# A change to a kernel

A Trainium2 kernel in raw Bass. Each change is traced through the code before it is run; then its result is given, and at the end why.

## The inputs

From the reference program:

~~~python
kernel_name = 'mk_decoder_preln_d1_seqx_r4_1216a4'
~~~

The reference program's inputs, by name, type and shape:

~~~text
x: float32 [4, 1024, 256]
ctx_1024: float32 [4, 77, 256]
L0_attn_Wq: float32 [256, 256]
L0_attn_bq: float32 [256]
L0_attn_Wk: float32 [256, 256]
L0_attn_bk: float32 [256]
L0_attn_Wv: float32 [256, 256]
L0_attn_bv: float32 [256]
L0_attn_Wo: float32 [256, 256]
L0_attn_bo: float32 [256]
L0_attn_orf: float32 [64, 16]
L0_xattn_Wq: float32 [256, 256]
L0_xattn_bq: float32 [256]
L0_xattn_Wk: float32 [256, 256]
L0_xattn_bk: float32 [256]
L0_xattn_Wv: float32 [256, 256]
L0_xattn_bv: float32 [256]
L0_xattn_Wo: float32 [256, 256]
L0_xattn_bo: float32 [256]
L0_ffn_gate_w: float32 [16, 256]
L0_ffn_w_gate_up: float32 [16, 256, 256]
L0_ffn_w_down: float32 [16, 128, 256]
L0_ffn_shared_w_gate: float32 [704, 256]
L0_ffn_shared_w_up: float32 [704, 256]
L0_ffn_shared_w_down: float32 [256, 704]
L0_ffn_shared_gate_w: float32 [1, 256]
~~~

## The kernel

This version passes the check below. Parts that the changes do not touch are left out, as marked.

~~~python
from contextlib import ExitStack
import concourse.bass as bass
from concourse import mybir
F32 = mybir.dt.float32
I32 = mybir.dt.int32
ALU = mybir.AluOpType
ACT = mybir.ActivationFunctionType
AX_X = mybir.AxisListType.X
P = 128
B, L, D = 4, 1024, 256
H, DK, M = 16, 16, 64
SKV = 77
E, FF, SFF = 16, 128, 704
T = B * L // P
TPC = 4
CH = T // TPC
CT = TPC * P
KD = D // P
HV = H * (DK + 1)
HV2 = 2 * (DK + 1)
PAIRS = H // 2
SF = [P] * (SFF // P) + ([SFF % P] if SFF % P else [])
NF = len(SF)
SW = (NF - 1) * P
assert 2 * SF[-1] == P
CB = 5
ST = (2 * T * P + E * (P - 1)) // P
ST = -(-ST // 8) * 8
EW = KD * 2 * FF + D
KEPS = 1e-6
LN_EPS = 1e-5
NCONST = 9
NLATE = 4
def wait(eng, sem, value):
    if not (isinstance(value, int) and value <= 0):
        eng.wait_ge(sem, value)
def decoder_layer(nc, x, ctxT, wqT, bq, wkT, bk, wvT, bv, woT, bo, orfT,
                  xwq, xbq, xwkT, xbk, xwvT, xbv, xwoT, xbo,
                  gwT, wgu, wdn, sgT, suT, sdT, ident_d, tri_d, normblk_d, desc16_d, iota_d, out):
    slots_x = nc.dram_tensor("slots_x", (ST * P, D), F32, kind="Internal").ap()
    slots_y = nc.dram_tensor("slots_y", (ST * P, D), F32, kind="Internal").ap()
    with ExitStack() as ctx:
        def sb(name, shape, dt=F32):
            return ctx.enter_context(nc.sbuf_tensor(name, shape, dt))[tuple(slice(None) for _ in shape)]
        def sem(name):
            return ctx.enter_context(nc.semaphore(name))
        def bank(name):
            return ctx.enter_context(nc.psum_tensor(name, [P, 512], F32))
        X = sb("X", [P, T, D])
        XT = sb("XT", [P, KD, T * P])
        XN3 = sb("XN3", [P, T * D])
        ARENA = sb("ARENA", [P, 12288])
        WA = sb("WA", [P, 4, KD, D])
        XWO = sb("XWO", [P, KD, D])
        VP = sb("VP", [P, B, D])
        GK = sb("GK", [P, KD, B * SKV])
        GQ = sb("GQ", [P, B * SKV])
        KVN = sb("KVN", [P, 2, B * HV])
        SG = sb("SG", [P, KD, SW])
        SU = sb("SU", [P, KD, SW])
        SGU = sb("SGU", [P, KD, P])
        SD = sb("SD", [P, NF, D])
        GW = sb("GW", [P, KD, E + 1])
        R = sb("R", [P, 4 * M])
        IDENT = sb("IDENT", [P, P])
        TRI = sb("TRI", [P, P])
        ONES = sb("ONES", [P, P])
        EPS = sb("EPS", [P, P])
        BQK = sb("BQK", [P, 2, KD])
        XB = sb("XB", [P, 3, KD])
        BVR = sb("BVR", [P, D])
        BOR = sb("BOR", [P, D])
        XBOR = sb("XBOR", [P, D])
        HALF = sb("HALF", [P, 4])
        DEN = sb("DEN", [P, TPC, H])
        REC = sb("REC", [P, TPC, H])
        SMX = sb("SMX", [P, 3, TPC])
        SOFT = sb("SOFT", [P, 3, TPC * SKV])
        PROBT = sb("PROBT", [P, CT])
        LOG = sb("LOG", [P, T, E + 1])
        RW = sb("RW", [P, 2, T])
        SIG = sb("SIG", [P, T])
        SLOT = sb("SLOT", [P, 2, T], I32)
        EID = sb("EID", [P, ST], I32)
        SMALL = sb("SMALL", [P, 12, T])
        DESC = sb("DESC", [P, E])
        IOTA = sb("IOTA", [P, ST])
        lnbuf = [[sb(f"ln{n}_{w}", [P, TPC] + s) for w, s in (("st", [6]), ("mv", [2]), ("ve", []), ("rstd", []))]
                 for n in range(3)]
        KDT = ARENA[:, 0:4096].rearrange("p (b q n) -> p b q n", b=2, q=4)
        QPHI = ARENA[:, 4096:8192].rearrange("p (i n) -> p i n", i=8)
        XBQ = ARENA[:, 11264:11264 + KD * P].rearrange("p (k n) -> p k n", k=KD)
# ... lines 93 to 95 left out
        XN = ARENA[:, 8192:9216].rearrange("p (j d) -> p j d", j=TPC)
        X2T = ARENA[:, 9216:10240].rearrange("p (h n) -> p h n", h=KD)
        AT = ARENA[:, 10240:11264].rearrange("p (h n) -> p h n", h=KD)
        ATT = ARENA[:, 11264:12288].rearrange("p (j d) -> p j d", j=TPC)
        WEXP = ARENA.rearrange("p (e n) -> p e n", e=E)
        VEXT = XN3[:, 0:8 * HV].rearrange("p (b j n) -> p b j n", b=2, j=TPC)
        KPHI = XN3[:, 2176:4224].rearrange("p (b n) -> p b n", b=2)
        n0 = 4224
        CTXT = XN3[:, n0:n0 + 616].rearrange("p (h n) -> p h n", h=KD)
        KT = XN3[:, n0 + 616:n0 + 1232].rearrange("p (h n) -> p h n", h=KD)
        VT = XN3[:, n0 + 1232:n0 + 1848].rearrange("p (h n) -> p h n", h=KD)
        XWQ, XWK, XWV = (XN3[:, n0 + 1848 + 512 * i:n0 + 2360 + 512 * i].rearrange("p (h n) -> p h n", h=KD)
                         for i in range(3))
        VSUM = XN3[:, 7608:7608 + HV]
        XN3T = XN3[:, :].rearrange("p (t d) -> p t d", t=T)
        ZERO = ARENA[:, 4096:6144]
        KVX = KVN[:, 0, :].rearrange("p (b n) -> p b n", b=B)
        NB = KVN[:, 1, :].rearrange("p (b n) -> p b n", b=B)
        HT = [KVN[:, i // 2, 512 * (i % 2):512 * (i % 2) + 512] for i in range(3)]
        SDIF, PEXP, PROB = (SOFT[:, i, :].rearrange("p (j n) -> p j n", j=TPC) for i in range(3))
        WQ, WK, WV, WO = (WA[:, i] for i in range(4))
        spare = WA[:, 1:3].rearrange("p w k n -> p (w k n)")
        KVXB = spare[:, 0:HV]
        GKB = spare[:, 272:272 + KD * 80].rearrange("p (k n) -> p k n", k=KD)
        GQB = spare[:, 432:432 + SKV]
        VPB = spare[:, 512:512 + D]
        SIL = [WA[:, i].rearrange("p k n -> p (k n)") for i in (0, 3)]
        TMP = [ARENA[:, 4096 + 512 * i:4608 + 512 * i] for i in range(5)]
        CUM = [ARENA[:, 6656 + 768 * i:7424 + 768 * i].rearrange("p (t e) -> p t e", e=E) for i in range(2)]
        GE = ARENA[:, 0:ST * E].rearrange("p (s e) -> p s e", e=E)
        XE = XN3[:, 0:1024].rearrange("p (b d) -> p b d", b=4)
        XET = XN3[:, 1024:1536].rearrange("p (b d) -> p b d", b=2)
        ESIL = XN3[:, 1536:1792].rearrange("p (b d) -> p b d", b=2)
        HE = XN3[:, 1792:2048].rearrange("p (b d) -> p b d", b=2)
        HET = XN3[:, 2048:2304].rearrange("p (b d) -> p b d", b=2)
        YE = XN3[:, 2304:3328].rearrange("p (b d) -> p b d", b=4)
        YG = XN3[:, 4096:8192].rearrange("p (b d) -> p b d", b=16)
        pT = [bank("pT0"), bank("pT1")]
        pK = [bank("pK0"), bank("pK1")]
        pF = [bank("pF0"), bank("pF1")]
        pO = [bank("pO0"), bank("pO1")]
        pN = [pK[0], pK[1], pO[0], pO[1]]
        pS = pT[1][:, 0:TPC * 80].rearrange("p (j n) -> p j n", j=TPC)
        pR = pT[0][:, 0:TPC * 32].rearrange("p (j n) -> p j n", j=TPC)
# ... lines 140 to 153 left out
        xbq_rdy = sem("xbq_rdy")
        ln = [[sem(f"ln{n}_{w}") for w in ("st", "mv", "ve", "rstd", "xn")] for n in range(3)]
        xt_save = [sem(f"xt_save{i}") for i in range(2)]
        t1_ps, t1_a, t1_d = sem("t1_ps"), sem("t1_a"), sem("t1_d")
# ... lines 158 to 166 left out
        qf_ps, q_exp = sem("qf_ps"), sem("q_exp")
        kvx_in, xat_in = sem("kvx_in"), sem("xat_in")
        n_ps, n_add, n_rec, att_rdy = sem("n_ps"), sem("n_add"), sem("n_rec"), sem("att_rdy")
        at_ps, at_a, at_d = sem("at_ps"), sem("at_a"), sem("at_d")
        wo_ps, x1 = sem("wo_ps"), sem("x1")
        t2_ps, t2_a, t2_d = sem("t2_ps"), sem("t2_a"), sem("t2_d")
        s_ps, s_add, s_max, s_dif, s_exp, s_step, prob = (sem(n) for n in ("s_ps", "s_add", "s_max", "s_dif", "s_exp", "s_step", "prob"))
        pt_ps, pt_ev = sem("pt_ps"), sem("pt_ev")
        o_ps, x2 = sem("o_ps"), sem("x2")
        t3_ps, t3_a, t3_d = sem("t3_ps"), sem("t3_a"), sem("t3_d")
# ... lines 177 to 191 left out
        def apart(eng):
            eng.sem_inc(passed, 1)
        def tok(a, c):
            return a[bass.ds(c * CT, CT), :].rearrange("(p j) d -> p j d", j=TPC)
        def feat(a):
            return a.rearrange("(k p) n -> p k n", p=P)
        block = ctx.enter_context(nc.Block())
        @block.sync
        def _(sp):
            n = [0] * 4
            for c, s in ((0, ld_x[0]), (1, ld_x[1])):
                sp.dma_start(X[:, TPC * c:TPC * c + TPC, :], tok(x, c)).then_inc(s, 16)
                for dst, src in (((WK, wkT), (WV, wvT)) if c == 0 else ()):
                    sp.dma_start(dst, feat(src)).then_inc(ld_kv, 16)
            for dst, src in ((CTXT, feat(ctxT)), (XWK, feat(xwkT)), (XWV, feat(xwvT)), (XWQ, feat(xwq)), (XWO, feat(xwoT))):
                sp.dma_start(dst, src).then_inc(ld_ctx, 16)
            for c in range(2, CH):
                sp.dma_start(X[:, TPC * c:TPC * c + TPC, :], tok(x, c)).then_inc(ld_x[2], 16)
            for dst, src in ((WQ, wqT), (WO, woT)):
                sp.dma_start(dst, feat(src)).then_inc(ld_attn, 16)
            for dst, src in ((SG, feat(sgT)[:, :, 0:SW]), (SU, feat(suT)[:, :, 0:SW]), (GW, feat(gwT)),
                             (SGU[:, :, 0:SF[-1]], feat(sgT)[:, :, SW:SFF]), (SGU[:, :, SF[-1]:P], feat(suT)[:, :, SW:SFF]),
                             (SD[:, 0:NF - 1, :], feat(sdT[0:(NF - 1) * P, :])), (SD[0:SF[-1], NF - 1, :], sdT[(NF - 1) * P:SFF, :])):
                sp.dma_start(dst, src).then_inc(ld_ffn, 16)
            sp.wait_ge(cleared, 7)
            flat = slots_x.rearrange("(p r) d -> p (r d)", p=P)
            per = ST * D // 10
            def zero(i):
                sp.dma_start(flat[:, bass.ds(i * per, per)], ZERO[:, 0:per]).then_inc(zeroed, 16)
            def save(c, src, rdy_a, rdy_d, n, s):
                sp.wait_ge(rdy_a, n)
                sp.wait_ge(rdy_d, n)
                sp.dma_start(XT[:, :, bass.ds(c * CT, CT)], src).then_inc(s, 16)
            zero(0)
            zero(1)
            with sp.Fori(0, B) as b:
                for i in range(2):
                    save(2 * b + i, X1T[:, i], t1_a, t1_d, 2 * b + i + 1, xt_save[i])
                    zero(2 * b + i + 2)
            with sp.Fori(0, CH) as d:
                sp.wait_ge(ln[2][4], TPC * (d + 1))
                sp.dma_start(XN3T[:, bass.ds(TPC * d, TPC), :], XN3C).then_inc(xt_save[1], 16)
# ... lines 234 to 242 left out
            def load(s, k):
                wait(sp, e_t, s - 3)
                sp.dma_start(XE[:, k % 4, :], slots_x[bass.ds(s * P, P), :]).then_inc(xe_in[k % 4], 16)
            def store(s, k):
                sp.wait_ge(e_yev, s + 1)
                sp.dma_start(slots_y[bass.ds(s * P, P), :], YE[:, k % 4, :]).then_inc(ye_out[k % 4], 16)
            for s in range(8):
                load(s, s)
            with sp.Fori(1, ST // 8) as g:
                for k in range(8):
                    load(8 * g + k, k)
# ... lines 254 to 262 left out
        def _(pool):
# ... lines 264 to 268 left out
            pool.memset(KVN[:, 0, :], 0.0).then_inc(cleared, 1)
            pool.memset(ZERO, 0.0).then_inc(cleared, 1)
            def rstd(c, n):
                _, mv, ve, rs = lnbuf[n]
                _, s_mv, s_ve, s_rstd, _ = ln[n]
                pool.wait_ge(s_mv, TPC * (c + 1))
                apart(pool)
                pool.tensor_scalar(ve[:, :], mv[:, :, 1], LN_EPS, None, ALU.add).then_inc(s_ve, 1)
                pool.wait_ge(s_ve, c + 1)
                pool.tensor_tensor(rs[:, :], ve[:, :], HALF[:, :], ALU.pow).then_inc(s_rstd, 1)
            pool.wait_ge(cleared, 2)
            def values_sum(c, par):
                pool.wait_ge(v_ev, 2 * c + 2)
                wait(pool, eps_ps, c)
                apart(pool)
                pool.tensor_tensor(VSUM, VEXT[:, par, 0, :], VEXT[:, par, 1, :], ALU.add).then_inc(v_sum, 1)
                for j in range(2, TPC):
                    pool.wait_ge(v_sum, 3 * c + j - 1)
                    pool.tensor_tensor(VSUM, VSUM, VEXT[:, par, j, :], ALU.add).then_inc(v_sum, 1)
            rstd(0, 0)
            pool.wait_ge(cleared, 7)
            with pool.Fori(0, B - 1) as b:
                for i in range(2):
                    rstd(2 * b + i + 1, 0)
                    values_sum(2 * b + i, i)
            rstd(CH - 1, 0)
            values_sum(CH - 2, 0)
            values_sum(CH - 1, 1)
            pool.wait_ge(ln[0][4], TPC * CH)
            pool.wait_ge(ld_late, 16 * NLATE)
            with pool.Fori(0, CH) as c:
                xc = X[:, bass.ds(TPC * c, TPC), :]
                pool.tensor_tensor(xc, xc, BOR[:, None, :].to_broadcast((P, TPC, D)), ALU.add).then_inc(bo_in, 1)
            def attn_state(c):
                wait(pool, n_ps, TPC * c)
                apart(pool)
                pool.tensor_copy(KVXB, KVX[:, c // 2, :]).then_inc(kvx_in, 1)
            def ctx_products(d):
                wait(pool, o_ps, 2 * d)
                apart(pool)
                pool.tensor_copy(GKB[:, :, 0:SKV], GK[:, :, bass.ds((d // 2) * SKV, SKV)]).then_inc(xat_in, 1)
                pool.tensor_copy(GQB, GQ[:, bass.ds((d // 2) * SKV, SKV)]).then_inc(xat_in, 1)
                pool.tensor_copy(VPB[0:SKV, :], VP[0:SKV, d // 2, :]).then_inc(xat_in, 1)
            pool.wait_ge(nb_ev, B)
            attn_state(0)
            rstd(0, 1)
            with pool.Fori(1, CH) as c:
                attn_state(c)
                ctx_products(c - 1)
                rstd(c - 1, 2)
                rstd(c, 1)
            ctx_products(CH - 1)
            rstd(CH - 1, 2)
            pool.wait_ge(slots_rdy, 1)
            pool.wait_ge(zeroed, 160)
            pool.wait_ge(xt_save[1], 16 * (B + CH))
            for t in range(T):
                for j in range(2):
                    pool.indirect_dma_start(slots_x, bass.IndirectOffsetOnAxis(ap=SLOT[:, j, t:t + 1], axis=0),
                                            XN3T[:, t, :], None).then_inc(sc, 16)
            for k in range(4):
                pool.wait_ge(ye_out[k], 16 * (ST // 4))
            for t in range(T):
                if t >= 8:
                    pool.wait_ge(comb, t - 7)
                for j in range(2):
                    k = 2 * (t % 8) + j
                    pool.indirect_dma_start(YG[:, k, :], None, slots_y,
                                            bass.IndirectOffsetOnAxis(ap=SLOT[:, j, t:t + 1], axis=0)).then_inc(yg_in[k], 16)
        @block.scalar
        def _(act):
            with nc.allow_non_contiguous_dma(reason="a few hundred bias values"):
                for dst, src in ((IDENT[:, :], ident_d),
                                 (BQK[:, 0, :], bq.rearrange("(k p) -> p k", p=P)), (BQK[:, 1, :], bk.rearrange("(k p) -> p k", p=P)),
                                 (BVR[:, :], bv[None, :].to_broadcast((P, D))),
                                 (XB[:, 0, :], xbq.rearrange("(k p) -> p k", p=P)), (XB[:, 1, :], xbk.rearrange("(k p) -> p k", p=P)),
                                 (XB[:, 2, :], xbv.rearrange("(k p) -> p k", p=P)),
                                 (XBOR[:, :], xbo[None, :].to_broadcast((P, D)))):
                    act.dma_start(dst, src).then_inc(ld_const, 16)
                act.wait_ge(cleared, 1)
                act.dma_start(R[64:128, :], normblk_d).then_inc(ld_const, 16)
                for h in range(4):
                    act.dma_start(R[DK * h:DK * h + DK, M * h:M * h + M], orfT).then_inc(orf_in, 16)
                for dst, src in ((BOR[:, :], bo[None, :].to_broadcast((P, D))), (TRI[:, :], tri_d),
                                 (DESC[:, :], desc16_d.to_broadcast((P, E))), (IOTA[:, :], iota_d.to_broadcast((P, ST)))):
                    act.dma_start(dst, src).then_inc(ld_late, 16)
            def exp_k(c, j, par):
                for half in range(2):
                    n = TPC * c + j
                    act.wait_ge(kf_ps, 2 * n + half + 1)
                    if half == 0:
                        wait(act, kv_ps, n - 1)
                    act.activation(KPHI[:, j % 2, 512 * half:512 * half + 512], pF[half][:, :], ACT.Exp).then_inc(k_exp, 1)
            def square(c, dst, bias, ps, lin, sq, qs=range(4)):
                for q in qs:
                    if q < 2:
                        act.wait_ge(lin, 2 * c + q + 1)
                        act.activation(dst[64:128, q, :], dst[0:64, q, :], ACT.Square).then_inc(sq, 1)
                    else:
                        r = 64 * (q % 2)
                        act.wait_ge(ps, 2 * c + 2)
                        act.activation(dst[0:64, q, :], pK[1][r:r + 64, :], ACT.Identity, bias=bias[r:r + 64, 1:2])
                        act.activation(dst[64:128, q, :], pK[1][r:r + 64, :], ACT.Square, bias=bias[r:r + 64, 1:2]).then_inc(sq, 1)
            def front(c, par):
                act.wait_ge(t1_ps, 2 * c + 1)
                wait(act, xt_save[par], 16 * ((c - par) // 2))
                act.copy(X1T[:, par, 0, :], pT[0][:, :]).then_inc(t1_a, 1)
            def body1(c, d, par):
                if d is not None:
                    exp_k(d, 0, 1 - par)
                if c is not None:
                    front(c, par)
                if d is not None:
                    exp_k(d, 1, 1 - par)
                if c is not None:
                    square(c, KDT[:, par], BQK[:, 1], k_ps, k_lin, k_sq)
                if d is not None:
                    exp_k(d, 2, 1 - par)
                    exp_k(d, 3, 1 - par)
            act.wait_ge(ld_const, 16 * NCONST)
            body1(0, None, 0)
            body1(1, 0, 1)
            with act.Fori(1, B) as b:
                body1(2 * b, 2 * b - 1, 0)
                body1(2 * b + 1, 2 * b, 1)
            body1(None, CH - 1, 0)
            def exp_q(c, lo, hi):
                for i in range(lo, hi):
                    act.wait_ge(qf_ps, 8 * c + i + 1)
                    act.activation(QPHI[:, i, :], pF[i % 2][:, :], ACT.Exp).then_inc(q_exp, 1)
            def body2(c, d, e):
# ... lines 400 to 403 left out
                if d is not None:
                    act.wait_ge(t2_ps, 2 * d + 1)
                    act.copy(X2T[:, 0, :], pT[0][:, :]).then_inc(t2_a, 1)
                if c is not None:
                    exp_q(c, 5, 8)
# ... lines 409 to 415 left out
                if d is not None:
                    act.wait_ge(pt_ps, d + 1)
                    act.copy(PROBT[0:SKV, :], pT[0][0:SKV, :]).then_inc(pt_ev, 1)
                if c is not None:
                    act.wait_ge(at_ps, 2 * c + 1)
# ... lines 421 to 423 left out
            body2(1, 0, None)
            with act.Fori(1, B) as b:
                body2(2 * b, 2 * b - 1, 2 * b - 2)
                body2(2 * b + 1, 2 * b, 2 * b - 1)
            def silu(u, f):
                i = NF * u + f
                act.wait_ge(g_ps, i + 1)
                wait(act, h_rdy, i - 1)
                act.activation(SIL[f % 2][P - SF[f]:P, :], pK[f % 2][0:SF[f], :], ACT.Silu).then_inc(silu_rdy, 1)
            def shared(u):
                for f in range(NF):
                    silu(u, f)
            def copy_x3(e, bank):
                act.wait_ge(t3_ps, 2 * e + 1)
                act.wait_ge(xt_save[0], 16 * (B + e))
                act.copy(X3T[:, 0, :], bank[:, :]).then_inc(t3_a, 1)
# ... lines 440 to 442 left out
            act.wait_ge(t2_ps, 2 * d + 1)
            act.copy(X2T[:, 0, :], pT[0][:, :]).then_inc(t2_a, 1)
            silu(0, 1)
            act.wait_ge(s_dif, d + 1)
            act.activation(PEXP, SDIF, ACT.Exp, scale=float(D) ** -0.5).then_inc(s_exp, 1)
            silu(0, 2)
            act.wait_ge(pt_ps, d + 1)
            act.copy(PROBT[0:SKV, :], pT[0][0:SKV, :]).then_inc(pt_ev, 1)
            silu(0, 3)
            copy_x3(d, pT[0])
# ... lines 453 to 456 left out
            silu(0, 5)
            with act.Fori(1, CB) as u:
                shared(u)
            def copy_xt(s, k):
                act.wait_ge(e_t, s + 1)
                wait(act, e_gu, s - 1)
                act.copy(XET[:, k % 2, :], pT[k % 2][:, 0:D]).then_inc(e_tev, 1)
            def silu_e(s, k):
                act.wait_ge(e_gu, s + 1)
                wait(act, e_h, s - 1)
                act.activation(ESIL[:, k % 2, :], pK[k % 2][:, 0:FF], ACT.Silu).then_inc(e_silu, 1)
            def copy_y(s, k, n):
                act.wait_ge(e_dn, s + 1)
                wait(act, ye_out[k % 4], 16 * n)
                act.copy(YE[:, k % 4, :], pO[k % 2][:, 0:D]).then_inc(e_yev, 1)
            for s in range(8):
                copy_xt(s, s)
                if s >= 1:
                    silu_e(s - 1, s - 1)
                if s >= 3:
                    copy_y(s - 3, s - 3, (s - 3) // 4)
            with act.Fori(1, ST // 8) as g:
                for k in range(8):
                    copy_xt(8 * g + k, k)
# ... lines 481 to 483 left out
            for s in range(ST - 3, ST):
                copy_y(s, s, s // 4)
            with act.Fori(CB, CH) as u:
                shared(u)
        @block.tensor
        def _(pe):
            def mm(out_, lhsT, rhs, start=True, stop=True, **kw):
                return pe.matmul(out_, lhsT, rhs, start=start, stop=stop, **kw)
            def project(dst, w, src, m):
                for k in range(KD):
                    last = mm(dst[:, 0:src[k].shape[-1]], w[:, k, m * P:m * P + P], src[k], start=(k == 0), stop=(k == KD - 1))
                return last
            def t1(c):
                pe.wait_ge(ln[0][4], TPC * (c + 1))
                wait(pe, v_ev, 2 * c)
                for h in range(KD):
                    for j in range(TPC):
                        last = pe.transpose(pT[h][:, j * P:j * P + P], XN[:, j, h * P:h * P + P], IDENT[:, :])
                    last.then_inc(t1_ps, 1)
            def k_proj(c, par):
                pe.wait_ge(t1_a, c + 1)
                pe.wait_ge(t1_d, c + 1)
                for m in range(KD):
                    project(pK[m][:, :], WK, [X1T[:, par, k, :] for k in range(KD)], m).then_inc(k_ps, 1)
            def v_proj(c, par, half):
                for j in (2 * half, 2 * half + 1):
                    for k in range(KD):
                        last = mm(pT[j // 2][:, D * (j % 2):D * (j % 2) + D], X1T[:, par, k, j * P:j * P + P], WV[:, k, :],
                                  start=(k == 0), stop=(k == KD - 1))
                    if j % 2:
                        last.then_inc(v_ps, 1)
            def k_feat(c, j, par):
                for half in range(2):
                    n = TPC * c + j
                    if j == 0:
                        pe.wait_ge(k_sq, 4 * c + 2 * half + 2)
                    wait(pe, k_exp, 2 * n - 1 + half)
                    for q in range(2):
                        last = mm(pF[half][:, 256 * q:256 * q + 256], KDT[:, par, 2 * half + q, j * P:j * P + P], R[:, :])
                    last.then_inc(kf_ps, 1)
            def kv(c, j, par):
                n = TPC * c + j
                if j == 0:
                    pe.wait_ge(v_ev, 2 * c + 2)
                first = j == 0 and par == 0
                if first:
                    wait(pe, kv_ev, c)
                pe.wait_ge(k_exp, 2 * n + 2)
                if j == 0:
                    pe.wait_ge(v_sum, 3 * c + 3)
                    mm(pO[0][:, 0:HV], EPS[:, :], VSUM, start=first, stop=False, skip_group_check=True).then_inc(eps_ps, 1)
                for p in range(PAIRS):
                    last = mm(pO[0][:, HV2 * p:HV2 * p + HV2], KPHI[:, j % 2, P * p:P * p + P],
                              VEXT[:, par, j, HV2 * p:HV2 * p + HV2], start=False, stop=(j == TPC - 1 and par == 1 and p == PAIRS - 1),
                              skip_group_check=True)
                last.then_inc(kv_ps, 1)
            def body1(c, d, par):
# ... lines 541 to 562 left out
            pe.wait_ge(ld_kv, 16 * 2)
            body1(0, None, 0)
            pe.wait_ge(ld_ctx, 16 * 5)
            pe.wait_ge(v_ev, 2)
            pe.wait_ge(k_sq, 4)
            W2 = B * SKV
            for m in range(KD):
                project(pT[m][:, 0:W2], XWK, [CTXT[:, 0, :], CTXT[:, 1, :]], m).then_inc(prep_ps, 1)
            for m in range(KD):
                project(pK[m][:, 0:W2], XWV, [CTXT[:, 0, :], CTXT[:, 1, :]], m).then_inc(prep_ps, 1)
            pe.wait_ge(prep_ev, 2)
            pe.wait_ge(xbq_rdy, 1)
            for m in range(KD):
                project(pF[m][:, 0:W2], XWQ, [KT[:, 0, :], KT[:, 1, :]], m).then_inc(prep_ps, 1)
            for k in range(KD):
                last = mm(pO[0][:, 0:W2], XBQ[:, k, :], KT[:, k, :], start=(k == 0), stop=(k == KD - 1))
            last.then_inc(prep_ps, 1)
            pe.wait_ge(prep_ev, 4)
            for b in range(B):
                dst = (pT[b // 2])[0:SKV, D * (b % 2):D * (b % 2) + D]
                for k in range(KD):
                    last = mm(dst, VT[:, k, b * SKV:b * SKV + SKV], XWO[:, k, :], start=(k == 0), stop=(k == KD - 1))
                last.then_inc(prep_ps, 1)
            pe.wait_ge(prep_ev, 11)
            pe.wait_ge(r_ready, 1)
            body1(1, 0, 1)
            with pe.Fori(1, B) as b:
                body1(2 * b, 2 * b - 1, 0)
                body1(2 * b + 1, 2 * b, 1)
            body1(None, CH - 1, 0)
            def q_proj(c):
                for m in range(KD):
                    project(pK[m][:, :], WQ, [XT[:, k, bass.ds(c * CT, CT)] for k in range(KD)], m).then_inc(q_ps, 1)
            def q_feat(c, lo, hi):
                for i in range(lo, hi):
                    pe.wait_ge(q_sq, 4 * c + i // 2 + 1)
                    if i < 2:
                        wait(pe, (t3_a, t3_d)[i], c - 2)
                    if i >= 2:
                        pe.wait_ge(q_exp, 8 * c + i - 1)
                    mm(pF[i % 2][:, :], R[:, P * (i % 2):P * (i % 2) + P], KDT[:, 0, i // 2, :]).then_inc(qf_ps, 1)
            def num(c, p):
                if p == 0:
                    pe.wait_ge(kvx_in, c + 1)
                    pe.wait_ge(q_sq, 4 * c + 4)
                pe.wait_ge(q_exp, 8 * c + p + 1)
                for j in (2, 3, 0, 1):
                    last = mm(pN[j][:, HV2 * p:HV2 * p + HV2], QPHI[:, p, j * P:j * P + P], KVXB[:, HV2 * p:HV2 * p + HV2])
                    if p == PAIRS - 1:
                        last.then_inc(n_ps, 1)
            def transpose_chunk(src, ps):
                for h in range(KD):
                    for j in range(TPC):
                        last = pe.transpose(pT[h][:, j * P:j * P + P], src(j, h), IDENT[:, :])
                    last.then_inc(ps, 1)
            def att_t(c):
                pe.wait_ge(att_rdy, c + 1)
                transpose_chunk(lambda j, h: ATT[:, j, h * P:h * P + P], at_ps)
            def wo(c, d):
                pe.wait_ge(at_a, c + 1)
                pe.wait_ge(at_d, c + 1)
                if d is not None:
                    pe.wait_ge(x2, 2 * d + 2)
                for j in range(TPC):
                    for k in range(KD):
                        last = mm(pO[j // 2][:, D * (j % 2):D * (j % 2) + D], AT[:, k, j * P:j * P + P], WO[:, k, :],
                                  start=(k == 0), stop=(k == KD - 1))
                    if j % 2:
                        last.then_inc(wo_ps, 1)
            def t2(d):
                pe.wait_ge(ln[1][4], TPC * (d + 1))
                wait(pe, r_ev, d)
                transpose_chunk(lambda j, h: XN[:, j, h * P:h * P + P], t2_ps)
            def scores(d, j):
                if j == 0:
                    pe.wait_ge(t2_a, d + 1)
                    pe.wait_ge(t2_d, d + 1)
                    pe.wait_ge(xat_in, 3 * (d + 1))
                for k in range(KD):
                    last = mm(pS[:, j, 0:SKV], X2T[:, k, j * P:j * P + P], GKB[:, k, 0:SKV], start=(k == 0), stop=(k == KD - 1))
                if j == TPC - 1:
                    last.then_inc(s_ps, 1)
            def prob_t(d):
                pe.wait_ge(prob, d + 1)
                for j in range(TPC):
                    last = pe.transpose(pT[0][0:SKV, j * P:j * P + P], PROB[:, j, :], IDENT[:, :])
                last.then_inc(pt_ps, 1)
            def out_x(c, d):
                pe.wait_ge(pt_ev, d + 1)
                if c is not None:
                    pe.wait_ge(n_add, 8 * c + 4)
                for j in range(TPC):
                    dst = pO[j // 2][:, D * (j % 2):D * (j % 2) + D]
                    for k in range(KD):
                        mm(dst, X2T[:, k, j * P:j * P + P], XWO[:, k, :], start=(k == 0), stop=False)
                    last = mm(dst, PROBT[0:SKV, j * P:j * P + P], VPB[0:SKV, :], start=False)
                    if j % 2:
                        last.then_inc(o_ps, 1)
            def t3(c, e, h, bank=pF):
                pe.wait_ge(ln[2][4], TPC * (e + 1))
                if c is not None:
                    pe.wait_ge(q_exp, 8 * c + 7 + h)
                for j in range(TPC):
                    last = pe.transpose(bank[h][:, j * P:j * P + P], XN3C[:, j, h * P:h * P + P], IDENT[:, :])
                last.then_inc(t3_ps, 1)
            def router(d):
                pe.wait_ge(t3_a, d + 1)
                pe.wait_ge(t3_d, d + 1)
                pe.wait_ge(r_ev, d + 1)
                for j in range(TPC):
                    for k in range(KD):
                        last = mm(pR[:, j, 0:E + 1], X3T[:, k, j * P:j * P + P], GW[:, k, :],
                                  start=(k == 0), stop=(k == KD - 1))
                last.then_inc(r_ps, 1)
            def body2(c, d, e):
                if c is not None:
                    q_feat(c, 2, 4)
                for p in range(PAIRS):
                    if c is not None:
                        num(c, p)
                        if p < 4:
                            q_feat(c, p + 4, p + 5)
                    if d is not None and p == 0:
                        t2(d)
                    if d is not None and p in (1, 2, 3, 4):
                        scores(d, p - 1)
                    if e is not None and p >= PAIRS - 2:
                        t3(c, e, p - (PAIRS - 2))
                if d is not None:
                    prob_t(d)
                    out_x(c, d)
                more = not (isinstance(c, int) and c == CH - 1)
                att_t(c)
                if more:
                    q_proj(c + 1)
                wo(c, d)
                if more:
                    q_feat(c + 1, 0, 2)
                if e is not None:
                    router(e)
            pe.wait_ge(ld_attn, 16 * 2)
            pe.wait_ge(xt_save[0], 16)
            q_proj(0)
            pe.wait_ge(kv_ev, 2 * B)
            banks = (pT[0], pT[1], pO[1], pT[0])
            for b in range(B):
                if b == B - 1:
                    pe.wait_ge(nb_ev, 1)
                mm(banks[b][:, 0:HV], EPS[:, :], KVX[:, b, :]).then_inc(nb_ps, 1)
            q_feat(0, 0, 2)
            pe.wait_ge(nb_ev, B)
            for i in range(2):
                pe.wait_ge(xt_save[i], 16 * B)
            body2(0, None, None)
            pe.wait_ge(ld_ffn, 16 * 7)
            body2(1, 0, None)
            with pe.Fori(1, B - 1) as b:
                body2(2 * b, 2 * b - 1, 2 * b - 2)
                body2(2 * b + 1, 2 * b, 2 * b - 1)
            for c in range(CH - 2, CH):
                body2(c, c - 1, c - 2)
            def gate_up(u, f):
                i = NF * u + f
                wait(pe, h_rdy, i - 1)
                src = [XT[:, k, bass.ds(u * CT, CT)] for k in range(KD)]
                if f == NF - 1:
                    project(pK[f % 2], SGU, src, 0).then_inc(g_ps, 1)
                else:
                    project(pK[f % 2], SG, src, f).then_inc(g_ps, 1)
                    project(pF[f % 2], SU, src, f).then_inc(u_ps, 1)
            def down(u, f):
                i = NF * u + f
                pe.wait_ge(h_rdy, i + 1)
                if f == 0:
                    wait(pe, s_res, TPC * u)
                for j in range(TPC):
                    last = mm(pO[j // 2][:, D * (j % 2):D * (j % 2) + D], HT[f % 3][0:SF[f], j * P:j * P + P], SD[0:SF[f], f, :],
                              start=(f == 0 and j % 2 == 0), stop=(f == NF - 1 and j % 2 == 1), skip_group_check=True)
                last.then_inc(d_ps, 1)
            def counts():
                pe.wait_ge(mask_rdy, 1)
                mm(pT[0][:, :], TRI[:, :], TMP[4])
                mm(pT[1][:, :], ONES[:, :], TMP[4]).then_inc(rt_ps, 1)
            def shared(u):
                gate_up(u, 0)
                for f in range(1, NF):
                    gate_up(u, f)
                    if isinstance(u, int) and u == 1 and f == 4:
                        counts()
                    down(u, f - 1)
                down(u, NF - 1)
            d = CH - 1
            pe.wait_ge(xt_save[0], 16 * (B + d - 1))
            for h in range(KD):
                t3(d, d - 1, h)
            pe.wait_ge(t3_a, d)
            pe.wait_ge(t3_d, d)
# ... lines 760 to 774 left out
            for h in range(KD):
                t3(None, d, h, pT)
            gate_up(0, 4)
            down(0, 3)
# ... lines 779 to 784 left out
            pe.wait_ge(xt_save[0], 16 * (B + CH))
            with pe.Fori(2, CB) as u:
                shared(u)
            pe.wait_ge(ld_exp, 16 * 3)
            pe.wait_ge(s_res, TPC * CB)
            pe.wait_ge(eid_rdy, 1)
            def experts_of(first, n):
                return nc.values_load_multi_w_load_instructions(
                    EID[0:1, bass.ds(first, n)], engines=[mybir.EngineType.PE], min_val=0, max_val=(E - 1) * EW,
                    skip_runtime_bounds_check_because="a count of at most E experts, held to E - 1, times EW")[1]
            def tx(s, k, n):
                pe.wait_ge(xe_in[k % 4], 16 * (n + 1))
                wait(pe, e_tev, s - 1)
                for h in range(KD):
                    last = pe.transpose(pT[k % 2][:, h * P:h * P + P], XE[:, k % 4, h * P:h * P + P], IDENT[:, :])
                last.then_inc(e_t, 1)
            def gu(s, k, w):
                pe.wait_ge(e_tev, s + 1)
                wait(pe, e_h, s - 1)
                for h in range(KD):
                    last = mm(pK[k % 2][:, 0:2 * FF], XET[:, k % 2, h * P:h * P + P], ARENA[:, bass.ds(w + h * 2 * FF, 2 * FF)],
                              start=(h == 0), stop=(h == KD - 1))
                last.then_inc(e_gu, 1)
            def th(s, k):
                pe.wait_ge(e_h, s + 1)
                wait(pe, e_htev, s - 1)
                pe.transpose(pF[k % 2][:, 0:P], HE[:, k % 2, :], IDENT[:, :]).then_inc(e_ht, 1)
            def dn(s, k, w):
                pe.wait_ge(e_htev, s + 1)
                wait(pe, e_yev, s - 1)
                mm(pO[k % 2][:, 0:D], HET[:, k % 2, :], ARENA[:, bass.ds(w + KD * 2 * FF, D)]).then_inc(e_dn, 1)
            w = experts_of(0, 8)
            for s in range(8):
# ... lines 818 to 822 left out
                if s >= 3:
                    dn(s - 3, s - 3, w[s - 3])
            with pe.Fori(1, ST // 8) as g:
                w = experts_of(8 * g - 4, 12)
                for k in range(8):
# ... lines 828 to 838 left out
            pe.wait_ge(e_yev, ST)
            with pe.Fori(CB, CH) as u:
                shared(u)
        @block.vector
        def _(dve):
            def stats(c, n):
                st, mv = lnbuf[n][0], lnbuf[n][1]
                for j in range(TPC):
                    dve.bn_stats(st[:, j, :], X[:, TPC * c + j, :]).then_inc(ln[n][0], 1)
                dve.wait_ge(ln[n][0], TPC * (c + 1))
                apart(dve)
                for j in range(TPC):
                    dve.bn_aggr(mv[:, j, :], st[:, j, :]).then_inc(ln[n][1], 1)
            def normalize(c, n, dst):
                mv, rs = lnbuf[n][1], lnbuf[n][3]
                dve.wait_ge(ln[n][3], c + 1)
                for j in range(TPC):
                    dve.tensor_scalar(dst(j), X[:, TPC * c + j, :], mv[:, j, 0:1], rs[:, j:j + 1],
                                      ALU.subtract, ALU.mult).then_inc(ln[n][4], 1)
            def linear(c, dst, bias, ps, lin):
                for q in range(2):
                    r = 64 * q
                    dve.wait_ge(ps, 2 * c + 1)
                    dve.tensor_scalar(dst[0:64, q, :], pK[0][r:r + 64, :], bias[r:r + 64, 0:1], None, ALU.add).then_inc(lin, 1)
            def body1(c, d, par):
                if c is not None:
                    dve.wait_ge(t1_ps, 2 * c + 2)
                    wait(dve, xt_save[par], 16 * ((c - par) // 2))
                    dve.tensor_copy(X1T[:, par, 1, :], pT[1][:, :]).then_inc(t1_d, 1)
                    if d is not None:
                        wait(dve, kf_ps, 8 * d)
                    linear(c, KDT[:, par], BQK[:, 1], k_ps, k_lin)
                    if d is not None:
                        wait(dve, kv_ps, TPC * d)
                    more = not (isinstance(c, int) and c == CH - 1)
                    if more:
                        stats(c + 1, 0)
                    for i in range(2):
                        if i == 1 and more:
                            normalize(c + 1, 0, lambda j: XN[:, j, :])
                        dve.wait_ge(v_ps, 2 * c + i + 1)
                        dve.tensor_tensor(
# ... lines 881 to 883 left out
                            ALU.add).then_inc(v_ev, 1)
                if d is not None and par == 0:
                    dve.wait_ge(kv_ps, TPC * (d + 1))
                    b = (d - 1) // 2
                    state = pO[0][:, 0:HV].rearrange("p (q e) -> p q e", q=PAIRS)
                    kvx = KVX[:, b, :].rearrange("p (q e) -> p q e", q=PAIRS)
                    dve.tensor_copy(kvx[0:64, :, 0:DK + 1], state[0:64, :, 0:DK + 1]).then_inc(kv_ev, 1)
# ... lines 891 to 911 left out
            dve.wait_ge(prep_ps, 7)
            dve.tensor_copy(GQ[:, :], pO[0][:, 0:W2]).then_inc(prep_ev, 1)
            for b in range(B):
                dve.wait_ge(prep_ps, 8 + (b | 1))
# ... lines 916 to 925 left out
            def sums(c):
                nb = NB[:, c // 2, :].rearrange("p (h e) -> p h e", h=H)
                for j in (2, 3, 0, 1):
                    dve.wait_ge(n_ps, TPC * c + (j + 2) % 4 + 1)
                    ns = pN[j][:, 0:HV].rearrange("p (h e) -> p h e", h=H)
                    dve.tensor_tensor(DEN[:, j, :], ns[:, :, DK], nb[:, :, DK], ALU.add).then_inc(n_add, 1)
                    dve.tensor_tensor(ATT[:, j, :].rearrange("p (h e) -> p h e", h=H), ns[:, :, 0:DK], nb[:, :, 0:DK],
                                      ALU.add).then_inc(n_add, 1)
            def divide(c):
                dve.wait_ge(n_add, 8 * c + 8)
                dve.reciprocal(REC[:, :, :], DEN[:, :, :]).then_inc(n_rec, 1)
                dve.wait_ge(n_rec, c + 1)
                att = ATT.rearrange("p j (h e) -> p j h e", h=H)
                dve.tensor_tensor(att, att, REC[:, :, :, None].to_broadcast((P, TPC, H, DK)), ALU.mult).then_inc(att_rdy, 1)
            def residual(c, ps, done):
                for i in range(2):
                    dve.wait_ge(ps, 2 * c + i + 1)
                    xc = X[:, bass.ds(TPC * c + 2 * i, 2), :]
                    dve.tensor_tensor(xc, pO[i][:, :].rearrange("p (j d) -> p j d", j=2), xc, ALU.add).then_inc(done, 1)
            def softmax(d):
                dve.wait_ge(s_ps, d + 1)
                dve.wait_ge(xat_in, 3 * (d + 1))
                dve.tensor_tensor(SDIF, pS[:, :, 0:SKV], GQB[:, None, :].to_broadcast((P, TPC, SKV)), ALU.add).then_inc(s_add, 1)
                dve.wait_ge(s_add, d + 1)
                dve.tensor_reduce(SMX[:, 0, :], SDIF, AX_X, ALU.max).then_inc(s_max, 1)
# ... lines 951 to 960 left out
            def body2(c, d, e):
                if d is not None:
                    normalize(d, 1, lambda j: XN[:, j, :])
                    dve.wait_ge(t2_ps, 2 * d + 2)
                    dve.tensor_copy(X2T[:, 1, :], pT[1][:, :]).then_inc(t2_d, 1)
                    softmax(d)
                if c is not None:
# ... lines 968 to 991 left out
                if c is not None:
                    dve.wait_ge(x1, 2 * c + 2)
                    apart(dve)
                    stats(c, 1)
# ... lines 996 to 999 left out
            for b in range(B):
                dve.wait_ge(nb_ps, b + 1)
                dve.tensor_copy(NB[:, b, :], (pT[0], pT[1], pO[1], pT[0])[b][:, 0:HV]).then_inc(nb_ev, 1)
            dve.memset(LOG[:, :, :], 0.0).then_inc(r_ev, 1)
            dve.wait_ge(r_ev, 1)
# ... lines 1005 to 1011 left out
            def hid(u, f):
                i = NF * u + f
                up = pF[f % 2]
                if f < NF - 1:
                    dve.wait_ge(u_ps, (NF - 1) * u + f + 1)
                else:
                    up = pK[f % 2]
                dve.wait_ge(silu_rdy, i + 1)
                wait(dve, d_ps, i - 2)
                dve.tensor_tensor(HT[f % 3][0:SF[f], :], SIL[f % 2][P - SF[f]:P, :], up[P - SF[f]:P, :], ALU.mult).then_inc(h_rdy, 1)
            def shared_out(u):
                dve.wait_ge(d_ps, NF * u + NF)
                for j in range(TPC):
                    t = TPC * u + j
                    dve.scalar_tensor_tensor(X[:, t, :], pO[j // 2][:, D * (j % 2):D * (j % 2) + D], SIG[:, bass.ds(t, 1)],
                                             X[:, t, :], ALU.mult, ALU.add).then_inc(s_res, 1)
            def shared(u):
                for f in range(NF):
                    hid(u, f)
                shared_out(u)
            steps = [0]
            def step(ins):
                steps[0] += 1
                ins.then_inc(rt, 1)
                dve.wait_ge(rt, steps[0])
            def te(i):
                return TMP[i].rearrange("p (t e) -> p t e", e=E)
            def over_e(a):
                return a[:, :, None].to_broadcast((P, T, E))
            MX, SUM, RSUM, M1, M2, PK1, PK2 = (SMALL[:, i, :] for i in range(7))
            desc = DESC[:, None, :].to_broadcast((P, T, E))
            def less_max():
                dve.wait_ge(r_ev, CH + 1)
                step(dve.tensor_reduce(MX, LOG[:, :, 0:E], AX_X, ALU.max))
                dve.tensor_tensor(te(0), LOG[:, :, 0:E], over_e(MX), ALU.subtract).then_inc(probe_max, 1)
            def gates_and_probabilities():
                dve.wait_ge(rt_a, 2)
                step(dve.tensor_scalar(SIG[:, :], SIG[:, :], 1.0, None, ALU.add))
                step(dve.reciprocal(SIG[:, :], SIG[:, :]))
                step(dve.tensor_reduce(SUM, te(1), AX_X, ALU.add))
                step(dve.reciprocal(RSUM, SUM))
                step(dve.tensor_tensor(te(2), te(1), over_e(RSUM), ALU.mult))
            def first_choice():
                step(dve.tensor_reduce(M1, te(2), AX_X, ALU.max))
                step(dve.tensor_tensor(te(0), te(2), over_e(M1), ALU.is_equal))
                step(dve.tensor_tensor(te(0), te(0), desc, ALU.mult))
                step(dve.tensor_reduce(PK1, te(0), AX_X, ALU.max))
                step(dve.tensor_tensor(te(1), desc, over_e(PK1), ALU.is_equal))
                step(dve.scalar_tensor_tensor(te(3), te(1), -4.0, te(2), ALU.mult, ALU.add))
            def second_choice():
                step(dve.tensor_reduce(M2, te(3), AX_X, ALU.max))
                step(dve.tensor_tensor(te(0), te(3), over_e(M2), ALU.is_equal))
                step(dve.tensor_tensor(te(0), te(0), desc, ALU.mult))
                step(dve.tensor_reduce(PK2, te(0), AX_X, ALU.max))
                step(dve.tensor_tensor(te(2), desc, over_e(PK2), ALU.is_equal))
                dve.tensor_tensor(te(4), te(1), te(2), ALU.add).then_inc(mask_rdy, 1)
            def weights():
                step(dve.tensor_tensor(SUM, M1, M2, ALU.add))
                step(dve.reciprocal(RSUM, SUM))
                step(dve.tensor_tensor(RW[:, 0, :], M1, RSUM, ALU.mult))
                step(dve.tensor_tensor(RW[:, 1, :], M2, RSUM, ALU.mult))
                step(dve.memset(CUM[0][:, 0:16, :], 0.0))
                step(dve.memset(CUM[1][:, 0:16, :], 0.0))
                step(dve.memset(TMP[3][:, 64:128], 0.0))
            tot = CUM[1]
            def running_counts():
                dve.wait_ge(rt_ps, 1)
                step(dve.tensor_copy(CUM[0][:, 16:48, :], pT[1][:, :].rearrange("p (t e) -> p t e", e=E)))
                for i in range(5):
                    a, b = CUM[i % 2], CUM[(i + 1) % 2]
                    step(dve.tensor_tensor(b[:, 16:48, :], a[:, 16:48, :], a[:, 16 - (1 << i):48 - (1 << i), :], ALU.add))
            end = [TMP[3][:, 64:88], TMP[3][:, 96:120]]
            def first_slots():
                cnt = TMP[3].bitcast(I32)
                step(dve.tensor_scalar(cnt[:, 0:E], tot[:, 47, :], float(P - 1), None, ALU.add))
                step(dve.tensor_scalar(cnt[:, E:2 * E], cnt[:, 0:E], 7, None, ALU.logical_shift_right))
                step(dve.tensor_copy(end[0][:, 8:24], cnt[:, E:2 * E]))
                step(dve.tensor_copy(TMP[3][:, 32:48], cnt[:, E:2 * E]))
                for i in range(4):
                    a, b = end[i % 2], end[(i + 1) % 2]
                    step(dve.tensor_tensor(b[:, 8:24], a[:, 8:24], a[:, 8 - (1 << i):24 - (1 << i)], ALU.add))
                step(dve.tensor_tensor(TMP[3][:, 128:144], end[0][:, 8:24], TMP[3][:, 32:48], ALU.subtract))
                step(dve.tensor_scalar(TMP[3][:, 144:160], TMP[3][:, 128:144], float(P), None, ALU.mult))
            def slots():
                step(dve.tensor_tensor(te(4), tot[:, 15:47, :], pT[0][:, :].rearrange("p (t e) -> p t e", e=E), ALU.add))
                step(dve.tensor_tensor(te(4), te(4), TMP[3][:, None, 144:160].to_broadcast((P, T, E)), ALU.add))
                for j in range(2):
                    step(dve.tensor_tensor(te(0), te(1 + j), te(4), ALU.mult))
                    step(dve.tensor_reduce(SMALL[:, 7 + j, :], te(0), AX_X, ALU.add))
                step(dve.tensor_copy(SLOT[:, 0, :], SMALL[:, 7, :]))
                dve.tensor_copy(SLOT[:, 1, :], SMALL[:, 8, :]).then_inc(slots_rdy, 1)
            def tile_experts():
                ends = end[0][:, None, 8:24].to_broadcast((P, ST, E))
                step(dve.tensor_tensor(GE, IOTA[:, :, None].to_broadcast((P, ST, E)), ends, ALU.is_ge))
                step(dve.tensor_reduce(TMP[0][:, 0:ST], GE, AX_X, ALU.add))
                dve.tensor_scalar(EID[:, :], TMP[0][:, 0:ST], float(E - 1), float(EW), ALU.min, ALU.mult).then_inc(eid_rdy, 1)
            def copy_x3(e, bank):
                dve.wait_ge(t3_ps, 2 * e + 2)
                dve.wait_ge(xt_save[0], 16 * (B + e))
                dve.tensor_copy(X3T[:, 1, :], bank[:, :]).then_inc(t3_d, 1)
            def logits(e):
                dve.wait_ge(r_ps, e + 1)
                dve.tensor_copy(LOG[:, TPC * e:TPC * e + TPC, :], pR[:, :, 0:E + 1]).then_inc(r_ev, 1)
# ... lines 1115 to 1119 left out
            dve.wait_ge(t2_ps, 2 * d + 2)
            dve.tensor_copy(X2T[:, 1, :], pT[1][:, :]).then_inc(t2_d, 1)
            hid(0, 1)
            softmax(d)
# ... lines 1124 to 1149 left out
            def hidden(s, k):
                dve.wait_ge(e_silu, s + 1)
                wait(dve, e_ht, s - 1)
                dve.tensor_tensor(HE[:, k % 2, :], ESIL[:, k % 2, :], pK[k % 2][:, FF:2 * FF], ALU.mult).then_inc(e_h, 1)
            def copy_ht(s, k):
                dve.wait_ge(e_ht, s + 1)
                wait(dve, e_dn, s - 1)
                dve.tensor_copy(HET[:, k % 2, :], pF[k % 2][:, 0:P]).then_inc(e_htev, 1)
            hidden(0, 0)
# ... lines 1159 to 1166 left out
            def combine(t):
                for j in range(2):
                    k = 2 * (t % 8) + j
                    dve.wait_ge(yg_in[k], 16 * (t // 8 + 1))
                    if j:
                        dve.wait_ge(comb1, t + 1)
                    dve.scalar_tensor_tensor(X[:, t, :], YG[:, k, :], RW[:, j, t:t + 1], X[:, t, :],
                                             ALU.mult, ALU.add).then_inc(comb if j else comb1, 1)
# ... lines 1175 to 1187 left out
_OUTS = [((B, L, D), "float32")]
def kernel(**inputs):
# ... lines 1190 to 1211 left out
    args = [nc.dram_tensor(k, v.shape, mb.dt.from_np(v.dtype), kind="ExternalInput").ap() for k, v in arrays.items()]
    shape, dtype = _OUTS[0]
    o = nc.dram_tensor("out_0", (B * L, D), mb.dt.from_np(np.dtype(dtype)), kind="ExternalOutput").ap()
# ... lines 1215 to 1218 left out
~~~

## The check

Each version is built for the chip and then run in the instruction-level simulator with its race detector on. The run must end, and the outputs must be finite and agree with the reference within bounds. A version can fail by a data race, a semaphore race, a deadlock, NaN or inf, wrong values, a read of memory that it has not written, or a refusal by the build. The simulator fills memory that was never written with NaN and refuses most reads of bytes that still belong to an earlier tile. The race detector takes semaphore waits and drains, with what follows from them, as order. Queue order serves between TensorE's matmuls and transposes, except in the row-tile case below; on another engine it does not order a compute instruction's write after an earlier compute instruction's read, whatever the distance. It also counts as data races, when nothing orders them, two engines on one PSUM bank and 32-partition quadrant, reads included; two matmuls from different row tiles of one tiling mode into one bank and quadrant; and two Pool instructions in which different Q7 cores both read or both write the same 16 partitions, the cores being counted from each operand's start partition. A wait on an engine's compute instruction covers its earlier compute instructions. Most reads of SBUF or PSUM bytes last written under another tensor's name are refused, padding included.

## Change 1, to the kernel above

~~~diff
--- before.py
+++ after.py
@@ -311,12 +311,16 @@
                 pool.tensor_copy(VPB[0:SKV, :], VP[0:SKV, d // 2, :]).then_inc(xat_in, 1)
             pool.wait_ge(nb_ev, B)
             attn_state(0)
+            attn_state(1)
             rstd(0, 1)
-            with pool.Fori(1, CH) as c:
-                attn_state(c)
-                ctx_products(c - 1)
+            ctx_products(0)
+            with pool.Fori(1, CH - 1) as c:
+                attn_state(c + 1)
                 rstd(c - 1, 2)
                 rstd(c, 1)
+                ctx_products(c)
+            rstd(CH - 2, 2)
+            rstd(CH - 1, 1)
             ctx_products(CH - 1)
             rstd(CH - 1, 2)
             pool.wait_ge(slots_rdy, 1)
@@ -648,14 +652,18 @@
                     last = pe.transpose(pT[0][0:SKV, j * P:j * P + P], PROB[:, j, :], IDENT[:, :])
                 last.then_inc(pt_ps, 1)
             def out_x(c, d):
+                if c is not None:
+                    pe.wait_ge(n_add, 8 * c + 4)
+                def dst(j):
+                    return pO[j // 2][:, D * (j % 2):D * (j % 2) + D]
+                for j in range(TPC):
+                    for k in range(KD):
+                        mm(dst(j), X2T[:, k, j * P:j * P + P], XWO[:, k, :], start=(k == 0 and j % 2 == 0), stop=False,
+                           skip_group_check=True)
                 pe.wait_ge(pt_ev, d + 1)
-                if c is not None:
-                    pe.wait_ge(n_add, 8 * c + 4)
                 for j in range(TPC):
-                    dst = pO[j // 2][:, D * (j % 2):D * (j % 2) + D]
-                    for k in range(KD):
-                        mm(dst, X2T[:, k, j * P:j * P + P], XWO[:, k, :], start=(k == 0), stop=False)
-                    last = mm(dst, PROBT[0:SKV, j * P:j * P + P], VPB[0:SKV, :], start=False)
+                    last = mm(dst(j), PROBT[0:SKV, j * P:j * P + P], VPB[0:SKV, :], start=False, stop=(j % 2 == 1),
+                              skip_group_check=True)
                     if j % 2:
                         last.then_inc(o_ps, 1)
             def t3(c, e, h, bank=pF):
@@ -686,10 +694,13 @@
                         t2(d)
                     if d is not None and p in (1, 2, 3, 4):
                         scores(d, p - 1)
-                    if e is not None and p >= PAIRS - 2:
-                        t3(c, e, p - (PAIRS - 2))
+                    if e is not None and p == PAIRS - 2:
+                        t3(c, e, 0)
                 if d is not None:
                     prob_t(d)
+                if e is not None:
+                    t3(c, e, 1)
+                if d is not None:
                     out_x(c, d)
                 more = not (isinstance(c, int) and c == CH - 1)
                 att_t(c)
~~~

### Trace

1. Hunks in order.
- Hunk 1 (Pool) moves `attn_state(c + 1)` ahead of `rstd(c - 1, 2)` and `rstd(c, 1)`, and puts `ctx_products(c)` at the end of the trip. It touches KVXB, GKB, GQB, VPB, kvx_in, xat_in, n_ps, o_ps and the ln semaphores.
- Hunk 2 (PE `out_x`) moves the `n_add` wait first, runs all eight X2T×XWO matmuls, then waits `pt_ev`, then runs four PROBT×VPB matmuls. The start and stop flags become one group per bank, pO[0] and pO[1].
- Hunk 3 (PE `body2`) leaves `t3(c, e, 0)` at p = 6 and moves `t3(c, e, 1)` behind `prob_t(d)`. It touches pF[1], t3_ps and q_exp.

2. Hunk 1, coverage. CH = 64/4 = 16 and B = 4, but TPC·CH must equal T = 8192·… and is resolved here: T = 4·1024/128 = 32, so CH = 8 = 2B. The new order is a0, a1, r(0,1), ctx0, then c = 1: a2, r(0,2), r(1,1), ctx1; c = 3: a4, r(2,2), r(3,1), ctx3; c = 6: a7, r(5,2), r(6,1), ctx6. The tail gives r(6,2), r(7,1), ctx7, r(7,2). Each call occurs exactly once, and each semaphore sees its counts in the old order. The `16` in the first sentence was wrong; 8 is the figure used below.

3. Does `attn_state(c + 1)` overwrite KVXB while `num(c)` reads it? It waits `n_ps` for TPC·(c+1). `num` increments n_ps only at `p == PAIRS - 1`, once for each of four j, so the value 4(c+1) is reached on the last matmul of chunk c. For a1 the value is 4, for a7 it is 28. Every read is over, and this also orders a1's write behind a0's, since num(0) waited on kvx_in 1. The index is (c+1)//2: a1 uses 0, a2 uses 1, a7 uses 3. All lie within B = 4, and the shifted loop variable is the kind already used in `ctx_products(c - 1)`.

4. Can that earlier wait block Pool in a cycle? While Pool stands at a(c+1) in trip c, PE must finish num(c) in `body2(c, c-1, c-2)`. Inside that span PE needs:
- `kvx_in` c+1: a(c), issued in trip c−1 (or before the loop for c = 1).
- t2(c−1): ln[1][4], hence r(c−1,1), issued in trip c−1 or before the loop.
- scores(c−1): xat_in 3c, hence ctx(c−1), at the end of trip c−1.
- t3(c, c−2, 0): hence r(c−2,2), in trip c−1.
All precede a(c+1). The first trip, c = 1, has a1, r(0,1) and ctx0 before the loop and e is None; the last, c = 6, has r(4,2) and r(5,1) from trip 5. For c = 7, a7 was issued in trip 6, and r(5,2), r(6,1) and ctx6 follow it there, which serve t3(7,5,·), t2(6) and scores(6). No edge runs from num(c) to r(c−1,2): that rstd needs stats after `out_x(c, c-1)`, which PE issues after num(c) anyway. The cycle does not exist.

5. ctx_products(c) overwrites GKB, GQB and VPB after o_ps 2c. That count is reached by the last PROBT matmul of `out_x(c, c-1)`, chunk d = c−1, still issued behind `pt_ev`. PE matmuls complete in program order, as the Trainium skill states on TensorE, so GKB and VPB reads are over. The GQB read on DVE leads to prob, prob_t, pt_ev and then o_ps, so it is ordered too. For c = 0 the wait is skipped; `nb_ev` B precedes it, and the WK/WV uses in that space belong to body1, over by then.

6. Pool's neighbours: a(c+1) is now followed by `rstd`, which opens with its own wait on `s_mv` and touches ve and rs, not KVXB. All new neighbours start at partition 0, so each Q7 core keeps its own 16 partitions. The `apart` count is unchanged at one per call.

7. Hunk 2, flags. For pO[0]: j = 0, k = 0 has start True and clears the bits of the whole bank on four quadrants. j = 0, k = 1 adds in columns 0–255. j = 1, k = 0 has start False; columns 256–511 have clear bits, so it overwrites; k = 1 adds. j = 2 starts pO[1] in the same way. Then the four PROBT matmuls add with start False on set bits. This is the idiom of the Trainium skill on PSUM: first_mm only on the first matmul in a bank, later groups on disjoint columns. Is any start issued in pO between the two passes? Only `pe.wait_ge(pt_ev, d + 1)` lies there. Old bits left by num cannot matter, because j = 0 and j = 2 clear them. `skip_group_check=True` stands on both passes, as `down` does with the same flags.

8. Are the first-pass writes early against a reader of pO? With c given, num(c) left pN[2] = pO[0] and pN[3] = pO[1]. `sums` goes j = 2, 3, 0, 1 with two n_add each, so `8 * c + 4` means both pO banks have been read. The remaining reads are in pK[0] and pK[1], untouched by out_x. With c None, the guard is gone from the first pass and `pt_ev` comes later. The tail call is left out; the last printed DVE reader of pO before it is residual x1 of chunk 7, which precedes stats(7,1). t2(7) waits for the normalization of that chunk, so PE is already ordered behind the read by then. Down for unit 0 also uses pO, but its early calls are partly left out.

9. X2T is valid for the first pass: `scores` at j = 0 waited `t2_a` and `t2_d`. It is not rewritten until t2_ps of the next chunk, behind out_x on PE. XWO comes from ld_ctx, waited early. PROBT is read only behind pt_ev. Residual reads pO[0] after o_ps 2d+1, on the last matmul of that bank, while PE writes pO[1].

10. Hunk 3: can the delayed t3 h = 1 deadlock? PE now needs `prob` d+1 first. DVE prints normalize, t2 copy, `softmax(d)`, and only then the c part and whatever follows; so copying X3T[:,1] on t3_ps 2e+2 cannot precede softmax(d). The middle of softmax is left out. ACT's X3T[:,0] copy, in left-out lines, needs of `t3_ps` only 2e+1, which t3 h = 0 still supplies at p = 6, before prob_t. If DVE copies X3T before `sums(c)`, t3 h = 1 still precedes the `n_add` wait in out_x, so that order also closes.

11. pF[1] ownership: t3 h = 1 waits `q_exp` 8c+8, the exp that last read pF[1]. The next write is q_feat(c+1, 0, 2) with i = 1, which waits t3_d for c−1 = e+1 and is issued after t3. The XN3C read remains signalled by t3_ps 2e+2, and router still waits t3_d. pT[0] from prob_t is evacuated before att_t, because out_x waits pt_ev.

12. No operand is new; engines and shapes are as before. No fault was found. The riskiest access is the early write of pO in out_x, closed by `pe.wait_ge(n_add, 8 * c + 4)` for numbered chunks and by the t2 chain in the tail. The left-out body2 and tail lines keep some doubt. The forecast is that the version passes.

Verdict before the run: it passes the check (chance of passing: 87 in 100).

### Result

The version failed with a data race.

~~~text
PsumBankConflict: PSUM bank conflict (core 0): PE WRITE(pO0) and the earlier DVE READ(pO0) both use PSUM bank 6, partitions 0-31, and nothing orders them: the earlier instruction is DVE instruction #178 and engine PE is only synchronized with DVE instructions through #177.
Prior Instruction I-4535 : DVE TensorTensor wait:S[wo_ps]>=1 out=[dt.float32@X_set:[[8192, 128], [1, 512]]] in=[dt.float32@pO0_set:[[512, 128], [1, 512]], dt.float32@X_set:[[8192, 128], [1, 512]]] op=AluOpType.add  update:S[x1]++1
Current Instruction I-2368 :  PE Matmult wait:S[q_exp]>=9 out=[dt.float32@pO0_set:[[512, 128], [1, 34]]] in=[dt.float32@WA_set+512:[[2048, 128], [1, 34]], dt.float32@ARENA_set+4352:[[12288, 128], [1, 128]]] start_tensor_calc=True stop_tensor_calc=True tile_size=(128, 128) tile_position=(0, 0) 
~~~

## Trying a fix

The PE matmult waiting for `q_exp` 9 is `num(1, 0)`, j = 2: 8·1 + 0 + 1 = 9, 34 columns of `pO[0]`. The DVE read, waiting for `wo_ps` 1 and raising `x1`, is the first half of `residual` for chunk 0. Formerly `attn_state(c)` followed `rstd(c - 1, 1)`, which waits for statistics taken after `x1` 2c, so `kvx_in` c + 1 also carried that order to PE. The new `attn_state(1)`, and `attn_state(c + 1)` in the loop, signal before that `rstd`; `t2(c - 1)`, which would restore the order, follows `num(c, 0)`. PE therefore needs both residual reads of chunk c - 1 finished before its first write to either `pO` bank. A wait for `x1` 2c in `num` gives this directly to every chunk and keeps the early copies; chunk 0 has no predecessor.

~~~diff
--- before.py
+++ after.py
@@ -609,4 +609,5 @@
                 if p == 0:
                     pe.wait_ge(kvx_in, c + 1)
+                    wait(pe, x1, 2 * c)
                     pe.wait_ge(q_sq, 4 * c + 4)
                 pe.wait_ge(q_exp, 8 * c + p + 1)
~~~

`x1` rises twice per chunk, so 2c covers the reads of `pO[0]` and `pO[1]` for chunk c - 1; `wait` skips c = 0. The matmuls of `wo(c - 1)` precede this wait on PE, and the old path required the same residuals, so no cycle should arise. Later `x1` increments need `wo(c)`, behind the wait. The remaining risk is a second fault in the split `out_x` or the later `t3`, whose DVE and tail partners are partly left out. Chance of passing: 87 in 100.

The patched version passed the check.

The run confirms that `wait(pe, x1, 2 * c)` removes the reported race and that nothing else fails the check; the patched version was not run on a chip. The patch cures the fault by a real order. It keeps the early Pool copies. It asks slightly more than the rule: the try's sentence that both `residual` reads must finish before the first write to either `pO` bank is too strict. The j = 2 matmul writes `pO[0]` and needs only `x1` 2c - 1; the j = 3 matmul writes `pO[1]` and needs 2c. The `pK` writes stand behind the wait too, without needing `x1`. The call of `residual` that raises `x1` stands in left-out lines; that it is this call is read from the semaphores in the message and from the printed wait for `x1` 2c + 2. The three hunks were tested only together.

## Why change 1 failed

The rule comes from the message and from the Trainium skill on PSUM: two engines on one bank and quadrant need ordering, reads included. Before the change, `kvx_in` supplied it only indirectly, through Pool's queue and DVE's `dve.wait_ge(x1, 2 * c + 2)` before `stats(c, 1)`. A chip can be harmed: the skill measures `PSUM_COLLISION` and wrong reads, and `num` could overwrite the output-projection sums before they are added (not run).

The trace in hindsight. Step 3 fell short; what it says is true. It asked whether `attn_state(c + 1)` overwrites KVXB, closed that correctly with `n_ps`, and stopped there. It never asked what PE had learned from `pe.wait_ge(kvx_in, c + 1)` besides the copy. Step 6 repeated the gap: when Pool's order changed, it checked only KVXB, ve and rs, `rstd`'s own wait on `s_mv`, the start partitions and the `apart` count.

Step 8 looked for early writes into pO only in `out_x`, and step 12 named that access riskiest. Step 12 is false in its forecast of a pass: the change held a fault that the trace did not find, and it was not in the access named riskiest. The matmuls of `num` were used as protection and never tested as writers against the preceding `wo` result, although the printed `pN = [pK[0], pK[1], pO[0], pO[1]]` and `residual` reading `pO[i]` show the shared banks.

Step 2 also opened with a wrong product and a false 16 before it settled on CH = 8.

To carry over. When a semaphore increment moves ahead of other waits on its queue, list everything its waiters learned through those waits, including when a shared PSUM bank was free, and check that each of these orders that is still needed has another path.
